# A change to a kernel

A Trainium2 kernel in raw Bass. Each change is traced through the code before it is run; then its result is given, and at the end why.

## The inputs

From the reference program:

~~~python
kernel_name = 'mk_recurrent_d1_jaxref_r8_442af5'
~~~

The reference program's inputs, by name, type and shape:

~~~text
L0_attn_x: float32 [2, 1024, 512]
L0_attn_Wq: float32 [512, 512]
L0_attn_Wkv: float32 [512, 256]
L0_attn_Wo: float32 [512, 512]
L0_attn_bo: float32 [512]
L0_ffn_gate_w: float32 [1376, 512]
L0_ffn_up_w: float32 [1376, 512]
L0_ffn_down_w: float32 [512, 1376]
L0_ffn_gate_a: float32 [16, 512]
L0_ffn_gate_b: float32 [1376, 16]
L0_ffn_up_a: float32 [16, 512]
L0_ffn_up_b: float32 [1376, 16]
L0_ffn_down_a: float32 [16, 1376]
L0_ffn_down_b: float32 [512, 16]
~~~

## The kernel

This version passes the check below. Parts that the changes do not touch are left out, as marked.

~~~python
from contextlib import ExitStack
from itertools import accumulate
import concourse.bass as bass
from concourse import mybir
F32 = mybir.dt.float32
F32R = mybir.dt.float32r
BF16 = mybir.dt.bfloat16
ACT = mybir.ActivationFunctionType
ALU = mybir.AluOpType
AX = mybir.AxisListType
P = 128
C = 512
LOWEST = -3.0e38
DMA = 16
B, T, D, F, R = 2, 1024, 512, 1376, 16
H, G = 32, 8
HD, REP = D // H, H // G
TOK = B * T
KT = D // P
NCH, TT = TOK // C, C // P
# ... lines 21 to 24 left out
NBLK = H * HD // P + 1
N = B * G
QT = T // P
ROWS = 3 * HD
AUG = ROWS + 2
# ... lines 30 to 37 left out
NJ = len(JOBS)
# ... lines 39 to 45 left out
UNITS = [[(qt, 0, P * (qt + 1), 0, True) for qt in range(4)], []]
for _qt in range(4, QT):
    UNITS[1] += [(_qt, 0, 512, 0, False), (_qt, 512, P * (_qt - 3), 1, True)]
UNIT = [(2 * pair + odd, a, spec) for a in range(2) for pair in range(REP // 2) for spec in UNITS[a] for odd in range(2)]
NU = len(UNIT)
NU_A = REP * len(UNITS[0])
S_BANKS, ST_BANKS = 3, 2
STREAM = []
for _g in range(N):
    for _w in range(NU):
        STREAM.append(("unit", NU * _g + _w))
        if _w == NU_A + 1:
            STREAM.append(("turn", 2 * _g))
        if _w == 1 and _g:
# ... lines 60 to 66 stand in the diff
STORE_O = [16, 4]
LOAD_SUMS = [20, 8]
INVERT = [24, 12]
# ... lines 70 to 98 stand in the diff
        yield "fold", 0, i
    for h in range(NH):
        for c in range(NCH):
            yield "hidden", h, c
            if c == 1:
# ... lines 104 to 106 left out
                yield "proj", *AFTER[SOON + h]
# ... lines 108 to 115 left out
KEYS = list(bank_order())
NUMBER = {key: u for u, key in enumerate(KEYS)}
NUMBER_STEPS = dict(zip(KEYS, accumulate(STEPS[kind] for kind, *_ in KEYS)))
TOTAL = sum(STEPS[kind] for kind, *_ in NUMBER)
LEAD = sum(STEPS[kind] for (kind, *_), u in NUMBER.items() if u <= NUMBER["proj", 1, 0])
EARLY = NUMBER_STEPS["fold", 0, 1] - FIRST_HIDDEN - LEAD
# ... lines 122 to 131 stand in the diff
        prior[kind, a, b] = sorted({last[n] for n in used} - {None})
        for n in used:
            last[n] = u
    return places, prior
BANKS, PRIOR = bank_places()
def interleave(attention, background, background_first=False):
    done = 0
    while done < LEAD:
        done += next(background)
    if not background_first:
        next(attention)
    for slot in range(SLOTS * (N + 1) + LAST_SLOTS):
# ... lines 144 to 161 left out
    for kind, n in STREAM:
# ... lines 163 to 176 left out
def layer(nc, x, Wq, Wkv, Wo, bo, gate_w, up_w, down_w, low_a, low_b, low_a_down, low_b_down, out):
# ... lines 178 to 182 left out
    with ExitStack() as ctx:
        def sbuf(stack, name, shape, dt=F32):
            return stack.enter_context(nc.sbuf_tensor(name, shape, dt))
# ... lines 186 to 189 left out
        def sem(name):
            return ctx.enter_context(nc.semaphore(name))
# ... lines 192 to 200 left out
        neg = sbuf(ctx, "neg_max", [P, REP, QT])
        neg_pad = sbuf(ctx, "neg_pad", [P, 2, REP * QT])
        neg_parts = neg_pad[:, :, :].rearrange("p a (h j t) -> p a h j t", h=REP, j=2)
        neg_rows = sbuf(ctx, "neg_rows", [REP * QT, 2, P])
        sums = sbuf(ctx, "sums", [P, 2, C // 32])
        inv = sbuf(ctx, "inv", [P, 2, C // 32])
# ... lines 207 to 209 left out
        with ExitStack() as first:
            xh = sbuf(first, "x_hi", [P, NCH, KT, C], F32R)
            xl = sbuf(first, "x_lo", [P, NCH, KT, C], F32R)
            wqh = sbuf(first, "wq_hi", [P, KT, H * HD], F32R)
            wq, wql = in_place(first, "wq", [P, KT, H * HD], "_lo")
# ... lines 215 to 221 stand in the diff
                small = sbuf(own, "small", [P, 5, TT])
                wkv = sbuf(own, "wkv", [P, KT, G, 2, HD])
                wkh = sbuf(own, "wk_hi", [P, KT, G, HD], F32R)
                wkl = sbuf(own, "wk_lo", [P, KT, G, HD], F32R)
            with ExitStack() as own:
                with ExitStack() as brief:
                    a_raw = sbuf(brief, "low_a_raw", [LR, 2, D])
                gs = sbuf(own, "gate", [P, C])
                th, hid_h = in_place(own, "tanh", [P, 2, C], "_hid_hi")
                a_gu = sbuf(own, "low_a", [LR, 2, D], F32R)
                with ExitStack() as brief:
                    b_raw = sbuf(brief, "low_b_raw", [LR, 2, F])
                wh = sbuf(own, "w_hi", [P, 2, 2, KT, P], F32R)
# ... lines 235 to 252 left out
        sb_ = [psum(f"s{i}") for i in range(S_BANKS)]
        st = [psum(f"st{i}") for i in range(ST_BANKS)]
        ob = psum("o")
        bank = [psum(f"bank{i}") for i in range(2)]
# ... lines 257 to 260 left out
        zero_stored = sem("zero_stored")
# ... lines 262 to 265 left out
        wq_landed = sem("wq_landed")
        wk_hi = sem("wk_hi_done")
        wk_lo = sem("wk_lo_done")
        wq_hi = sem("wq_hi")
        wq_lo = sem("wq_lo")
        x_landed = [sem(f"x_landed{i}") for i in range(2)]
        x0_landed = [sem(f"x0_landed{t}") for t in range(TT)]
        ln = sem("ln_step")
# ... lines 274 to 280 stand in the diff
        v_copied = sem("v_copied")
        v_stored = [sem(f"v_stored{i}") for i in range(2)]
        low_landed = sem("low_landed")
# ... lines 284 to 307 left out
        cl_done = sem("cl_done")
        r1_done = sem("r1_done")
        r2_done = sem("r2_done")
# ... lines 311 to 316 stand in the diff
        m_step = sem("m_step")
        m_split = sem("m_split")
        m_turned = sem("m_turned")
# ... lines 320 to 332 left out
        out_tiles = out.rearrange("b t d -> (b t) d").rearrange("(n p) d -> n p d", p=P)
        q_dram = s["q"].rearrange("b h r t -> (b h) r t")
        k_dram = s["k"].rearrange("g b j e t -> (g b) (j e) t")
# ... lines 336 to 342 stand in the diff
            return PROJECTED.index((c, blk))
# ... lines 344 to 350 stand in the diff
            src = low_b_down if n == 3 else low_a_down[:, 512 * n:512 * n + BT_COLS[n]]
            return ring[0:LR, (RAW_LOW + n) % 8, 0:src.shape[-1]], src
        def low_down_split(n):
            return bT_d if n == 3 else a_d[:, 512 * n:512 * n + BT_COLS[n]]
        def head_rows(h, n):
            return slice(64 * (h % 2), 64 * (h % 2) + n)
        block = ctx.enter_context(nc.Block())
        @block.gpsimd
        def _(pool):
# ... lines 360 to 374 left out
            def attention():
                for i, n in rounds():
                    j, h = divmod(n, REP)
                    if 0 <= i < N and h == REP - 1 and DIAGONAL[j]:
                        job = NJ * i + j
                        pool.wait_ge(exp_done, REP * (job + 1))
                        for col in DIAGONAL[j]:
                            blk = prob[:, job % 3, :, col:col + P]
# ... lines 383 to 393 left out
            def low_hidden(h, c):
                hp, n = rows[h], NCH * h + c
                pool.wait_ge(hid_hi, n + 1)
                pool.wait_ge(hid_done, n + 1)
                pool.tensor_tensor(hid_l[0:hp, n % 2], hid[0:hp, n % 2], hid_h[0:hp, n % 2], ALU.subtract)\
                    .then_inc(hid_lo, 1)
# ... lines 400 to 407 stand in the diff
                        yield at - done
                        done = at
                        if h or c:
                            low_hidden(*divmod(NCH * h + c - 1, NCH))
                        yield STEPS["hidden"] - KT
                        done += STEPS["hidden"] - KT
# ... lines 414 to 437 left out
        @block.sync
        def _(sp):
            def load_x(c):
# ... lines 441 to 446 stand in the diff
                sp.wait_ge(p_lo, n + 1)
                hi = ph[:, n % 2].bitcast(F32)
                lo = pl[:, n % 2].bitcast(F32)
                if blk < KEYS_BLOCK:
                    dst = s["q"][b, blk * (P // HD):(blk + 1) * (P // HD), 0:ROWS, t0:t0 + C]\
                        .rearrange("h (j e) t -> h j e t", j=3)
                    parts = (hi, hi, lo)
                else:
                    dst = s["k"][:, b, :, :, t0:t0 + C]
                    parts = (hi, lo, hi)
                for j, part_ in enumerate(parts):
                    sp.dma_start(dst[:, j], part_).then_inc(p_stored[n % 2], DMA)
            def store_value(c):
                b, t0 = divmod(c * C, T)
                sp.wait_ge(v_copied, c + 1)
# ... lines 462 to 469 stand in the diff
                elif before >= RAW_LOW:
                    sp.wait_ge(low_lo, 2 + before - RAW_LOW + 1)
                elif before >= 0:
                    wait_filled(sp, ("fold", *divmod(before, 2)))
                if n < RAW_LOW:
                    h, i = divmod(n, 2)
                    dst, src = ring[0:rows[h], n % 8], raw_weights[i][h * P:h * P + rows[h]]
                elif n < RAW_DOWN:
                    dst, src = low_down_piece(n - RAW_LOW)
                else:
                    h = n - RAW_DOWN
                    dst = ring[:, n % 8].rearrange("p (k h) -> p k h", k=KT)[:, :, 0:rows[h]]
                    src = down_w.rearrange("(k p) h -> p k h", p=P)[:, :, h * P:h * P + rows[h]]
                sp.dma_start(dst, src).then_inc(raw_landed[n % 8], DMA)
# ... lines 484 to 492 left out
            def load_hidden(t):
                if t >= 2:
                    wait_filled(sp, ("down", t - 2, 0))
                else:
                    sp.wait_ge(zero_stored, (B + 2) * DMA)
# ... lines 498 to 514 left out
                sp.dma_start(rr[:, t % 3], s["r"][b, a, :, t0:t0 + P].rearrange("(o g k) n -> o g k n", o=1, k=KT)
                             .to_broadcast((HD, G, KT, P))).then_inc(c_landed[t % 3], DMA)
                sp.dma_start(xt[:, t % 3], x_tiles[t]).then_inc(c_landed[t % 3], DMA)
            def store_out(t):
# ... lines 519 to 544 stand in the diff
                for i in range(2):
                    yield STEPS["fold"]
                    load_more_raw(i)
                for h in range(NH):
# ... lines 549 to 590 left out
            def attention():
                for i, n in rounds():
                    if n == LOAD and i + 1 < N:
                        g = i + 1
                        blk = g % G // 2
                        newest = max(projection(c, part_) for c, part_ in (
# ... lines 597 to 614 stand in the diff
                    for p in entries_due(i, n):
                        kind, m = STREAM[p]
                        if kind == "turn":
                            g, a = divmod(m, 2)
                            sp.wait_ge(m_copied, m + 1)
                            for h in range(REP):
                                r0 = 64 * (h % 2) + ROWS
                                sp.dma_start(q[r0:r0 + 2, g % 2, h // 2, C * a:C * (a + 1)].bitcast(F32)
                                             .rearrange("r (a n) -> r a n", n=P),
                                             neg_rows[QT * h:QT * (h + 1), a, :]).then_inc(m_landed[a], DMA)
                    for a in range(2):
                        g = i - a
                        if 0 <= g < N:
                            if n == STORE_O[a]:
                                sp.wait_ge(o_copied, 2 * g + a + 1)
                                sp.dma_start(s["o"][g // G, a].rearrange("r (g h) n -> g h r n", h=REP)[g % G],
                                             o_sb[:, a]).then_inc(o_stored[a], DMA)
                            if n == LOAD_SUMS[a]:
                                sp.wait_ge(o_stored[a], DMA * (g + 1))
                                sp.dma_start(sums[:, a], s["o"][g // G, a, HD, REP * (g % G):REP * (g % G + 1)]
                                             .rearrange("h (s n) -> (h s) n", s=32)).then_inc(sums_landed[a], DMA)
                            if n == STORE_INV[a]:
                                sp.wait_ge(inv_done, 2 * g + a + 1)
                                sp.dma_start(s["r"][g // G, a, REP * (g % G):REP * (g % G + 1)]
                                             .rearrange("h (s n) -> (h s) n", s=32), inv[:, a])\
                                    .then_inc(r_stored[a], DMA)
# ... lines 641 to 649 stand in the diff
                sp.dma_start(s["q"][b, :, ROWS:, :].rearrange("h r (a n) -> h (r a) n", n=C), prob[:, 0, 0])\
                    .then_inc(zero_stored, DMA)
            for j in range(2):
                sp.dma_start(s["hid"][j, FULL, rows[-1]:].rearrange("p (a n) -> (p a) n", n=C), prob[:, 0, 0])\
                    .then_inc(zero_stored, DMA)
            sp.wait_ge(const, 4)
            for a in range(2):
                for h in range(2):
                    r0 = 64 * h + ROWS
# ... lines 659 to 664 left out
        def _(pe):
            def take_bank(key):
                for u in PRIOR[key]:
                    for read in read_out(*KEYS[u]):
                        pe.wait_ge(*read)
                return bank_of(key)
            def turn_x(c, kt):
                pe.wait_ge(xn_ready, c + 1)
                out_ = take_bank(("turn", c, kt))
                for t in range(TT):
                    mm = pe.transpose(out_[:, t * P:(t + 1) * P], x_in[:, c % 2, t, kt * P:(kt + 1) * P], ident[:, :])
# ... lines 676 to 684 stand in the diff
                for kt in range(KT):
                    if blk < KEYS_BLOCK:
                        lh, ll = (w[:, kt, blk * P:(blk + 1) * P] for w in (wqh, wql))
                    else:
                        lh, ll = (w[:, kt].rearrange("p g e -> p (g e)") for w in (wkh, wkl))
                    mm = matmul_hi_lo(pe, out_[:, :], lh, ll, xh[:, c, kt], xl[:, c, kt], kt == 0, kt == KT - 1)
                    if kt == KT - 1:
# ... lines 692 to 701 stand in the diff
                    yield 1
            def fold(h, i):
                n = 2 * h + i
# ... lines 705 to 707 left out
                out_ = take_bank(("fold", h, i))
                for kt in range(KT):
                    pe.matmul(out_[:, kt * P:kt * P + hp], ring[0:hp, n % 8, kt * P:(kt + 1) * P], ident[0:hp, 0:hp],
                              is_transpose=True, start=kt == 0, stop=False, skip_group_check=True)
                yield 1
                for kt in range(KT):
                    mm = pe.matmul(out_[:, kt * P:kt * P + hp], a_gu[:, i, kt * P:(kt + 1) * P],
                                   bT[:, i, h * P:h * P + hp], start=False, stop=kt == KT - 1, skip_group_check=True)
                mm.then_inc(filled, 1)
                yield 1
            def hidden(h, c):
# ... lines 719 to 722 left out
                for cross in range(2):
                    if cross:
                        pe.wait_ge(crossed, NCH * h + c + 1)
                    for kt in range(KT):
                        for w_, x_ in ((wh, xh), (wl, xh), (wh, xl)):
                            for odd in range(2):
                                i = odd ^ cross
                                half = head_rows(odd, HALF_ROWS)
                                mm = pe.matmul(bank[i][0:hp, :], w_[half, h % 2, i, kt, 0:hp], x_[half, c, kt],
                                               start=not cross and kt == 0 and w_ is wh and x_ is xh,
                                               stop=cross == 1 and kt == KT - 1 and x_ is xl)
                        if kt == KT - 1:
                            mm.then_inc(filled if cross else crossed, 1)
                        yield 1
            def fold_down(h):
# ... lines 738 to 741 left out
                out_ = take_bank(("down_fold", h, 0))
# ... lines 743 to 750 left out
            def down(t):
                pe.wait_ge(d_lo, NH)
                pe.wait_ge(hin_landed[t % 2], DMA * (t // 2 + 1))
                out_ = take_bank(("down", t, 0))
                for h in range(NH):
                    hp = rows[h]
                    mm = matmul_hi_lo(pe, out_[:, :], hin[0:hp, t % 2, 0, h], hin[0:hp, t % 2, 1, h], dh[0:hp, h], dl[0:hp, h],
                                      h == 0, h == NH - 1)
                    if h == NH - 1:
                        mm.then_inc(filled, 1)
                    yield 1
            def output(t):
                pe.wait_ge(wo_lo, KT)
                pe.wait_ge(cl_done, t + 1)
                out_ = take_bank(("out", t, 0))
                for kb in range(KT):
                    mm = matmul_hi_lo(pe, out_[:, :], ch[:, t % 3, kb], cl[:, t % 3, kb], woh[:, kb], wol[:, kb],
                                      kb == 0, kb == KT - 1)
                    if kb == KT - 1:
                        mm.then_inc(filled, 1)
# ... lines 771 to 785 stand in the diff
                    yield from fold(0, i)
                for h in range(NH):
                    for c in range(NCH):
                        yield from hidden(h, c)
                        if c == 1:
                            if h + 1 < NH:
                                for i in range(2):
                                    yield from fold(h + 1, i)
                            yield from project(*AFTER[SOON + h])
                for h in range(NH):
                    yield from fold_down(h)
                for t in range(NT):
                    yield from down(t)
                    if 1 <= t <= NT // 2:
                        yield from output(t - 1)
                for t in range(NT // 2, NT):
                    yield from output(t)
            def wait_score_bank(p):
                if p >= S_BANKS:
                    kind, n = STREAM[p - S_BANKS]
                    pe.wait_ge(s_read if kind == "unit" else m_copied, n + 1)
# ... lines 807 to 816 stand in the diff
                for odd in range(2):
                    half = head_rows(odd, HALF_ROWS)
                    pe.matmul(sb_[(p + odd) % S_BANKS][:, 0:wd], q[half, g % 2, h // 2, qt * P:(qt + 1) * P],
                              k[half, g % 2, k0:k0 + wd], start=True, stop=True).then_inc(s_done, 1)
            def turn_max(n):
                p = POSITION["turn", n]
                pe.wait_ge(m_split, n + 1)
                wait_score_bank(p)
                pe.transpose(sb_[p % S_BANKS][0:REP * QT, 0:P], neg_pad[:, n % 2], ident[:, :]).then_inc(m_turned, 1)
            def scores_t(i, n):
                j, h = divmod(n, REP)
                at = SLOTS * i + n
                if h == 0 and (j == 0 or HALF[j] > HALF[j - 1]):
                    pe.wait_ge(m_landed[HALF[j]], REP * DMA * (i + 1))
                if at >= ST_BANKS:
                    pe.wait_ge(exp_done, at)
                for kt, q0, q1, col in JOBS[j]:
                    for odd in range(2):
                        half = head_rows(odd, HALF_ROWS)
                        mm = pe.matmul(st[odd][:, col:col + q1 - q0], k[half, i % 2, kt * P:(kt + 1) * P],
                                       q[half, i % 2, h // 2, q0:q1], start=True, stop=True)
                        if kt == JOBS[j][-1][0]:
                            mm.then_inc(st_done, 1)
            def context(job):
# ... lines 841 to 843 left out
                else:
                    pe.wait_ge(exp_done, REP * (job + 1))
# ... lines 846 to 849 left out
                for kt, q0, q1, col in JOBS[j]:
                    for h in range(REP):
                        mm = pe.matmul(ob[32 * h:32 * h + 2 * HD, q0 % C:q0 % C + q1 - q0],
# ... lines 853 to 855 left out
                mm.then_inc(pv_done, 1)
            def attention():
                for i, n in rounds():
                    if 0 <= i < N and n % 2 == 0:
                        scores_t(i, n)
                    for p in entries_due(i, n):
                        kind, m = STREAM[p]
                        if kind == "turn":
                            turn_max(m)
                        elif m % 2 == 0:
                            score_pair(m)
                    j, h = divmod(n, REP)
                    last = NJ * i + j - 1
                    if h == CONTEXT and 0 <= last < NJ * N:
                        for back in TOGETHER.get(last % NJ, []):
                            context(last - last % NJ + back)
                    yield
            interleave(attention(), background())
        @block.scalar
        def _(act):
# ... lines 876 to 886 stand in the diff
                wait_filled(act, key)
                if n >= 2:
                    act.wait_ge(p_stored[n % 2], 3 * DMA * (n // 2))
                nc.scalar.activation(ph[:, n % 2], bank_of(key)[:, :], ACT.Copy).then_inc(p_hi, 1)
            def copy_value(c):
                key = ("value", c, 0)
                wait_filled(act, key)
                if c >= 2:
                    act.wait_ge(v_stored[c % 2], DMA)
                nc.scalar.activation(vs[:, c % 2].rearrange("p g t e -> p t g e"),
                                     bank_of(key)[:, :].rearrange("p (t g e) -> p t g e", t=TT, g=G),
                                     ACT.Copy).then_inc(v_copied, 1)
            def split_low():
                act.wait_ge(low_landed, 2 * DMA)
                nc.scalar.activation(a_gu[:, :, :], a_raw[:, :, :], ACT.Copy).then_inc(low_hi, 1)
                nc.scalar.activation(bT[:, :, :], b_raw[:, :, :], ACT.Copy).then_inc(low_hi, 1)
            def split_low_down(n):
# ... lines 904 to 907 left out
                nc.scalar.activation(low_down_split(n), low_down_piece(n)[0], ACT.Copy).then_inc(low_hi, 1)
            def split_weight(h, i):
                key = ("fold", h, i)
                hp = rows[h]
                wait_filled(act, key)
                nc.scalar.activation(wh[:, h % 2, i, :, 0:hp],
                                     bank_of(key)[:, :].rearrange("p (k h) -> p k h", k=KT)[:, :, 0:hp],
                                     ACT.Copy).then_inc(w_hi, 1)
            def read_gate(h, c):
                key = ("hidden", h, c)
                hp = rows[h]
                n = NCH * h + c
                wait_filled(act, key)
                if n:
                    act.wait_ge(up_read, n)
                nc.scalar.activation(gs[0:hp], bank[0][0:hp, :], ACT.Copy, scale=0.5).then_inc(gate_copied, 1)
                if n >= 2:
                    act.wait_ge(hid_stored[n % 2], 2 * DMA * (n // 2))
                nc.scalar.activation(th[0:hp, n % 2], bank[0][0:hp, :], ACT.Tanh, scale=0.5).then_inc(gate_read, 1)
            def split_down(h):
                key = ("down_fold", h, 0)
                wait_filled(act, key)
                nc.scalar.activation(dh[0:rows[h], h], bank_of(key)[0:rows[h], :], ACT.Copy).then_inc(d_hi, 1)
            def split_wo(kb):
                act.wait_ge(wo_landed, 2 * DMA)
                nc.scalar.activation(woh[:, kb], wo[:, kb], ACT.Copy).then_inc(wo_hi, 1)
            def split_hidden(n):
                hp = rows[n // NCH]
                act.wait_ge(hid_done, n + 1)
                nc.scalar.activation(hid_h[0:hp, n % 2], hid[0:hp, n % 2], ACT.Copy).then_inc(hid_hi, 1)
            def tanh_y(t):
                key = ("down", t, 0)
                wait_filled(act, key)
                if t:
                    act.wait_ge(y_done, t)
                nc.scalar.activation(yt[:, :], bank_of(key)[:, :], ACT.Tanh, scale=0.5).then_inc(yt_done, 1)
            def split_context(t):
# ... lines 945 to 947 left out
                nc.scalar.activation(ch[:, t % 3], cr[:, t % 3], ACT.Copy).then_inc(ch_done, 1)
            def background():
                root(0)
                act.wait_ge(wk_landed, DMA)
# ... lines 952 to 974 stand in the diff
                split_low()
                for i in range(2):
                    yield STEPS["fold"]
# ... lines 978 to 1027 left out
            def copy_max(n):
                g, a = divmod(n, 2)
                act.wait_ge(m_turned, n + 1)
                if g:
                    act.wait_ge(m_landed[a], REP * DMA * g)
                nc.scalar.activation(neg_rows[:, a], sb_[POSITION["turn", n] % S_BANKS][0:REP * QT, 0:P],
                                     ACT.Copy).then_inc(m_copied, 1)
            def copy_context(g, a):
# ... lines 1036 to 1040 left out
                nc.scalar.activation(o_sb[:, a], ob[:, :], ACT.Copy).then_inc(o_copied, 1)
            def attention():
                for i, n in rounds():
                    if 0 <= i < N:
                        exponential(i, n)
                    for p in entries_due(i, n):
                        kind, m = STREAM[p]
# ... lines 1048 to 1055 left out
        def _(dve):
            def layernorm(c):
                base, sl = 8 * c, c % 2
                def step(n, ins):
                    ins.then_inc(ln, 1)
                    dve.wait_ge(ln, base + n + 1)
                if c:
                    dve.wait_ge(x_landed[sl], DMA * ((c + 1) // 2))
                for t in range(TT):
                    if c == 0:
                        dve.wait_ge(x0_landed[t], DMA)
                    ins = dve.bn_stats(stats[:, t], x_in[:, sl, t])
                step(0, ins)
                for t in range(TT):
                    ins = dve.bn_aggr(mv[:, t], stats[:, t])
                step(1, ins)
                ve, std, y, a, r = (small[:, n] for n in range(5))
                step(2, dve.tensor_scalar(ve, mv[:, :, 1], 1e-5, None, ALU.add))
                dve.wait_ge(std_ready, c + 1)
                step(3, dve.reciprocal(y, std))
                step(4, dve.tensor_tensor(a, y, y, ALU.mult))
                step(5, dve.tensor_tensor(r, a, ve, ALU.mult))
                step(6, dve.tensor_scalar(a, r, -0.5, 1.5, ALU.mult, ALU.add))
                step(7, dve.tensor_tensor(r, y, a, ALU.mult))
                for t in range(TT):
                    ins = dve.tensor_scalar(x_in[:, sl, t], x_in[:, sl, t], mv[:, t, 0:1], r[:, t:t + 1],
                                            ALU.subtract, ALU.mult)
# ... lines 1083 to 1089 stand in the diff
                dve.wait_ge(p_hi, n + 1)
                dve.tensor_tensor(pl[:, n % 2], bank_of(key)[:, :], ph[:, n % 2], ALU.subtract).then_inc(p_lo, 1)
            def low_of_low():
                at = slice(BESIDE_ROWS, 2 * BESIDE_ROWS)
                dve.wait_ge(low_hi, 1)
                dve.tensor_tensor(a_gu[at], a_raw[at], a_gu[at], ALU.subtract).then_inc(low_lo, 1)
                at = slice(2 * BESIDE_ROWS, 3 * BESIDE_ROWS)
                dve.wait_ge(low_hi, 2)
                dve.tensor_tensor(bT[at], b_raw[at], bT[at], ALU.subtract).then_inc(low_lo, 1)
            def low_of_low_down(n):
                at = slice(2 * BESIDE_ROWS, 3 * BESIDE_ROWS) if n == 3 else slice(BESIDE_ROWS, 2 * BESIDE_ROWS)
                dst = low_down_split(n)[at]
                dve.wait_ge(low_hi, 2 + n + 1)
                dve.tensor_tensor(dst, low_down_piece(n)[0][at], dst, ALU.subtract).then_inc(low_lo, 1)
            def low_weight(h, i):
                key = ("fold", h, i)
                hp = rows[h]
                dve.wait_ge(w_hi, 2 * h + i + 1)
                dve.tensor_tensor(wl[:, h % 2, i, :, 0:hp],
                                  bank_of(key)[:, :].rearrange("p (k h) -> p k h", k=KT)[:, :, 0:hp],
                                  wh[:, h % 2, i, :, 0:hp], ALU.subtract).then_inc(w_lo, 1)
            def read_up(h, c):
# ... lines 1112 to 1116 left out
                elif n == 0:
                    for i in range(2):
                        dve.wait_ge(v_stored[i], DMA * NCH // 2)
                dve.wait_ge(gate_copied, n + 1)
                dve.tensor_tensor(hid[0:hp, n % 2], bank[1][0:hp, :], gs[0:hp], ALU.mult).then_inc(up_read, 1)
            def low_down(h):
                key = ("down_fold", h, 0)
                hp = rows[h]
                dve.wait_ge(d_hi, h + 1)
                dve.tensor_tensor(dl[0:hp, h], bank_of(key)[0:hp, :], dh[0:hp, h], ALU.subtract).then_inc(d_lo, 1)
            def low_wo(kb):
                dve.wait_ge(wo_hi, kb + 1)
                dve.tensor_tensor(wol[:, kb], wo[:, kb], woh[:, kb], ALU.subtract).then_inc(wo_lo, 1)
            def gate_y(t):
                key = ("down", t, 0)
# ... lines 1132 to 1139 left out
            def combine(t):
                key = ("out", t, 0)
                wait_filled(dve, key)
                if t:
                    dve.wait_ge(r2_done, t)
                dve.tensor_tensor(r1[:, :], bank_of(key)[:, :], bias[:, :], ALU.add).then_inc(r1_done, 1)
                dve.wait_ge(r1_done, t + 1)
                dve.wait_ge(y_done, t + 1)
                dve.scalar_tensor_tensor(out=ring[:, t % 8], in0=r1[:, :], scalar=0.5, in1=ring[:, t % 8],
# ... lines 1149 to 1174 stand in the diff
                low_of_low()
                for i in range(2):
                    yield STEPS["fold"]
# ... lines 1178 to 1230 left out
            def split_max(g, a):
                n = 2 * g + a
                tiles = slice(4 * a, 4 * a + 4)
                dve.wait_ge(s_read, NU * g + (NU if a else NU_A))
# ... lines 1235 to 1240 left out
                dve.tensor_tensor(neg_parts[:, a, :, 1].bitcast(F32R), neg[:, :, tiles], neg_parts[:, a, :, 0],
                                  ALU.subtract).then_inc(m_split, 1)
# ... lines 1243 to 1247 left out
            def attention():
                for i, n in rounds():
                    for p in entries_due(i, n):
                        kind, m = STREAM[p]
# ... lines 1252 to 1287 left out
~~~

## The check

Each version is built for the chip and then run in the instruction-level simulator with its race detector on. The run must end, and the outputs must be finite and agree with the reference within bounds. A version can fail by a data race, a semaphore race, a deadlock, NaN or inf, wrong values, a read of memory that it has not written, or a refusal by the build. The simulator fills memory that was never written with NaN and refuses most reads of bytes that still belong to an earlier tile. The race detector takes semaphore waits and drains, with what follows from them, as order. Queue order serves between TensorE's matmuls and transposes, except in the row-tile case below; on another engine it does not order a compute instruction's write after an earlier compute instruction's read, whatever the distance. It also counts as data races, when nothing orders them, two engines on one PSUM bank and 32-partition quadrant, reads included; two matmuls from different row tiles of one tiling mode into one bank and quadrant; and two Pool instructions in which different Q7 cores both read or both write the same 16 partitions, the cores being counted from each operand's start partition. A wait on an engine's compute instruction covers its earlier compute instructions. Most reads of SBUF or PSUM bytes last written under another tensor's name are refused, padding included.

## Change 1, to the kernel above

~~~diff
--- before.py
+++ after.py
@@ -60,7 +60,7 @@
             STREAM.append(("turn", 2 * _g - 1))
 STREAM.append(("turn", 2 * N - 1))
 POSITION = {entry: p for p, entry in enumerate(STREAM)}
-LOAD = 1
+LOAD, LOAD_V = 1, 19
 FIRST_UNIT, UNIT_SLOTS = 6, 39
 CONTEXT = 2
 COPY_O = [15, 3]
@@ -70,29 +70,31 @@
 STORE_INV = [25, 13]
 LAST_SLOTS = 16
 KEYS_BLOCK = NBLK - 1
-BESIDE = [(0, 0), (1, 0), (0, 1)]
-AFTER = [(1, 1), (0, 2), (1, 2), (0, 3), (1, 3)] + [(c, blk) for blk in range(NBLK - 1) for c in (2, 3)]
-PROJECTED = []
-for _c in range(NCH):
-    PROJECTED += [(_c, KEYS_BLOCK)] + BESIDE[_c:_c + 1]
-PROJECTED += AFTER
+LEADING = [(c, blk) for c in range(2) for blk in (KEYS_BLOCK, 0)]
+BESIDE = {2: (0, 1), 3: (1, 1)}
+AFTER = [(0, 2), (1, 2), (0, 3), (1, 3)] + [(c, blk) for blk in range(NBLK - 1) for c in (2, 3)]
+PROJECTED = LEADING + [p for c in BESIDE for p in (BESIDE[c], (c, KEYS_BLOCK))] + AFTER
 RAW_LOW, RAW_DOWN = 2 * NH, 2 * NH + 4
 RAWS = RAW_DOWN + NH
 STEPS = dict(turn=1, proj=KT, value=TT, fold=2, hidden=2 * KT, down_fold=2, down=NH, out=KT)
 FIRST_HIDDEN = 6
-SOON = 2
+SOON = 1
 NORMALISE_AT, ROUND_AT, LOWER_AT = 2, 4, 6
 WO_STEPS = 2
 def bank_order():
-    for k in range(KT):
-        yield "turn", 0, k
-    for c in range(NCH):
+    for c in range(2):
+        for k in range(KT):
+            yield "turn", c, k
+    for c, blk in LEADING:
+        yield "proj", c, blk
+    for c in range(2):
+        yield "value", c, 0
+    for c in BESIDE:
+        for k in range(KT):
+            yield "turn", c, k
+        yield ("proj", *BESIDE[c])
         yield "proj", c, KEYS_BLOCK
         yield "value", c, 0
-        if c + 1 < NCH:
-            for k in range(KT):
-                yield "turn", c + 1, k
-            yield ("proj", *BESIDE[c])
     for c, blk in AFTER[:SOON]:
         yield "proj", c, blk
     for i in range(2):
@@ -122,10 +124,12 @@
 MIDDLE = SLOTS * N
 TAIL = TOTAL - LEAD - EARLY - MIDDLE
 def bank_places():
-    last, turn, places, prior = [None, None], 0, {}, {}
+    last, turn, places, prior = [None] * 8, 0, {}, {}
     for u, (kind, a, b) in enumerate(KEYS):
         if kind == "hidden":
             used = (0, 1)
+        elif u < 8:
+            used = (u,)
         else:
             used, turn = (turn,), 1 - turn
         places[kind, a, b] = used
@@ -215,7 +219,7 @@
             ph = sbuf(first, "proj_hi", [P, 2, C], F32R)
             pl = sbuf(first, "proj_lo", [P, 2, C], F32R)
             with ExitStack() as own:
-                xT = sbuf(own, "xT", [P, KT, C])
+                xT = sbuf(own, "xT", [P, 2, KT, C])
                 vs = sbuf(own, "v_sb", [P, 2, G, TT, HD])
                 stats = sbuf(own, "stats", [P, TT, 6])
                 mv = sbuf(own, "mean_var", [P, TT, 2])
@@ -274,7 +278,9 @@
         std_ready = sem("std_ready")
         xn_ready = sem("xn_ready")
         xT_hi = sem("xT_hi")
+        xT_copied = sem("xT_copied")
         xT_lo = sem("xT_lo")
+        xT_lo_late = sem("xT_lo_late")
         p_hi = sem("p_hi")
         p_lo = sem("p_lo")
         p_stored = [sem(f"p_stored{i}") for i in range(2)]
@@ -311,6 +317,7 @@
         r3_done = sem("r3_done")
         out_stored = [sem(f"out_stored{i}") for i in range(8)]
         loaded = [[sem(f"loaded{i}_{pair}") for pair in range(2)] for i in range(2)]
+        first_loaded = [sem(f"first_loaded{pair}") for pair in range(2)]
         v_loaded = [sem(f"v_loaded{i}") for i in range(3)]
         s_done = sem("s_done")
         s_read = sem("s_read")
@@ -336,7 +343,7 @@
         v_dram = s["v"].rearrange("g b p t e -> (g b) p t e")
         raw_weights = (gate_w, up_w)
         def bank_of(key):
-            return bank[BANKS[key][0]]
+            return (*bank, *sb_, *st, ob)[BANKS[key][0]]
         def wait_filled(engine, key):
             engine.wait_ge(filled, NUMBER[key] + 1)
         def projection(c, blk):
@@ -344,7 +351,7 @@
         def read_out(kind, a, b):
             if kind == "hidden":
                 return (gate_read, NCH * a + b + 1), (up_read, NCH * a + b + 1)
-            return dict(turn=(xT_hi, KT * a + b + 1), proj=(p_lo, (kind == "proj" and projection(a, b)) + 1), value=(v_copied, a + 1),
+            return dict(turn=(xT_copied, KT * a + b + 1), proj=(p_lo, (kind == "proj" and projection(a, b)) + 1), value=(v_copied, a + 1),
                         fold=(w_lo, 2 * a + b + 1), down_fold=(d_lo, a + 1), down=(y_done, a + 1),
                         out=(r1_done, a + 1))[kind],
         def low_down_piece(n):
@@ -400,8 +407,24 @@
             def low_context(t):
                 pool.wait_ge(ch_done, t + 1)
                 pool.tensor_tensor(cl[:, t % 3], cr[:, t % 3], ch[:, t % 3], ALU.subtract).then_inc(cl_done, 1)
+            def low_x(c, kt):
+                pool.wait_ge(xT_copied, KT * c + kt + 1)
+                pool.tensor_tensor(xl[:, c, kt], xT[:, c % 2, kt], xh[:, c, kt], ALU.subtract).then_inc(xT_lo_late, 1)
+            def low_query_weights(blk):
+                cols = slice(blk * P, (blk + 1) * P)
+                pool.wait_ge(wq_hi, blk + 1)
+                pool.tensor_tensor(wql[:, :, cols], wq[:, :, cols], wqh[:, :, cols], ALU.subtract).then_inc(wq_lo, 1)
             def background():
+                pool.wait_ge(wk_hi, 1)
+                pool.tensor_tensor(wkl[:, :, :, :], wkv[:, :, :, 0], wkh[:, :, :, :], ALU.subtract).then_inc(wk_lo, 1)
+                for blk in range(NBLK - 1):
+                    low_query_weights(blk)
                 done = 0
+                for c in BESIDE:
+                    for kt in range(KT):
+                        yield NUMBER_STEPS["turn", c, kt] - done
+                        done = NUMBER_STEPS["turn", c, kt]
+                        low_x(c, kt)
                 for h in range(NH):
                     for c in range(NCH):
                         at = NUMBER_STEPS["hidden", h, c] - STEPS["hidden"] + KT
@@ -441,6 +464,15 @@
                 if c >= 2:
                     wait_filled(sp, ("turn", c - 2, KT - 1))
                 sp.dma_start(x_in[:, c % 2], x_rows[c]).then_inc(x_landed[c % 2], DMA)
+            def load_first():
+                for a in range(2):
+                    sp.wait_ge(p_stored[a], 3 * DMA)
+                sp.wait_ge(zero_stored, DMA * (B + 2))
+                for h in range(2):
+                    sp.dma_start(k[head_rows(h, ROWS), 0, 0:C].bitcast(F32), k_dram[0][:, 0:C]).then_inc(first_loaded[0], DMA)
+                for h in range(REP):
+                    sp.dma_start(q[head_rows(h, AUG), 0, h // 2, 0:C].bitcast(F32), q_dram[h][:, 0:C])\
+                        .then_inc(first_loaded[h // 2], DMA)
             def store_projection(c, blk):
                 n = projection(c, blk)
                 b, t0 = divmod(c * C, T)
@@ -462,8 +494,8 @@
                 sp.dma_start(s["v"][:, b].rearrange("g p t e -> p g t e")[:, :, t0 // P:t0 // P + TT],
                              vs[:, c % 2]).then_inc(v_stored[c % 2], DMA)
             def load_raw(n):
-                if n == 0:
-                    wait_filled(sp, ("turn", NCH - 1, KT - 1))
+                if n in (0, 4):
+                    wait_filled(sp, ("turn", 2 + n // 4, KT - 1))
                 before = n - 8
                 if before >= RAW_DOWN:
                     wait_filled(sp, ("down_fold", before - RAW_DOWN, 0))
@@ -519,26 +551,32 @@
                 sp.wait_ge(r3_done, t + 1)
                 sp.dma_start(out_tiles[t], ring[:, t % 8]).then_inc(out_stored[t % 8], DMA)
             def background():
-                yield KT * STEPS["turn"]
-                load_x(2)
-                for c in range(NCH):
+                for c in range(2):
+                    yield KT * STEPS["turn"]
+                    load_x(2 + c)
+                for c, blk in LEADING:
+                    yield STEPS["proj"]
+                    store_projection(c, blk)
+                    if (c, blk) == (0, 0):
+                        load_first()
+                for c in range(2):
+                    yield STEPS["value"]
+                    store_value(c)
+                for c in BESIDE:
+                    yield KT * STEPS["turn"]
+                    for n in range(4 * (c - 2), 4 * (c - 2) + 4):
+                        load_raw(n)
+                    yield STEPS["proj"]
+                    store_projection(*BESIDE[c])
                     yield STEPS["proj"]
                     store_projection(c, KEYS_BLOCK)
                     yield STEPS["value"]
                     store_value(c)
-                    if c + 1 < NCH:
-                        yield KT * STEPS["turn"]
-                        if c + 3 < NCH:
-                            load_x(c + 3)
-                        yield STEPS["proj"]
-                        store_projection(*BESIDE[c])
                 for i in range(2):
                     sp.wait_ge(v_stored[i], DMA * NCH // 2)
                 sp.wait_ge(xn_ready, NCH)
                 sp.dma_start(a_raw[:, :, :], low_a).then_inc(low_landed, DMA)
                 sp.dma_start(b_raw[:, :, :], low_b).then_inc(low_landed, DMA)
-                for n in range(8):
-                    load_raw(n)
                 for c, blk in AFTER[:SOON]:
                     yield STEPS["proj"]
                     store_projection(c, blk)
@@ -597,18 +635,21 @@
                             (2 * (g // G), blk), (2 * (g // G) + 1, blk), (2 * (g % 2) + 1, KEYS_BLOCK)))
                         for a in range(2):
                             sp.wait_ge(p_stored[a], 3 * DMA * len(range(a, newest + 1, 2)))
-                        for a in range(2):
-                            sp.wait_ge(v_stored[a], DMA * (g % 2 + 1))
                         if g < 2:
                             sp.wait_ge(zero_stored, DMA * (B + 2))
                         else:
                             sp.wait_ge(st_done, SLOTS * (g - 1))
+                        cols = slice(0, T) if g else slice(C, T)
                         for h in range(2):
-                            sp.dma_start(k[head_rows(h, ROWS), g % 2].bitcast(F32), k_dram[g])\
+                            sp.dma_start(k[head_rows(h, ROWS), g % 2, cols].bitcast(F32), k_dram[g][:, cols])\
                                 .then_inc(loaded[g % 2][0], DMA)
                         for h in range(REP):
-                            sp.dma_start(q[head_rows(h, AUG), g % 2, h // 2].bitcast(F32), q_dram[REP * g + h])\
+                            sp.dma_start(q[head_rows(h, AUG), g % 2, h // 2, cols].bitcast(F32), q_dram[REP * g + h][:, cols])\
                                 .then_inc(loaded[g % 2][h // 2], DMA)
+                    if n == LOAD_V and i + 1 < N:
+                        g = i + 1
+                        for a in range(2):
+                            sp.wait_ge(v_stored[a], DMA * (g % 2 + 1))
                         if g >= 3:
                             sp.wait_ge(pv_done, NJ * (g - 2))
                         sp.dma_start(v[:, g % 3, :, 0], v_dram[g]).then_inc(v_loaded[g % 3], DMA)
@@ -641,9 +682,9 @@
                     yield
             for t in range(TT):
                 sp.dma_start(x_in[:, 0, t], x_tiles[t]).then_inc(x0_landed[t], DMA)
+            load_x(1)
             sp.dma_start(wkv[:, :, :, :, :].rearrange("p k g a e -> p k (g a e)"),
                          Wkv.rearrange("(k p) n -> p k n", p=P)).then_inc(wk_landed, DMA)
-            load_x(1)
             sp.dma_start(wq[:, :, :], Wq.rearrange("(k p) n -> p k n", p=P)).then_inc(wq_landed, DMA)
             sp.wait_ge(zero_made, 1)
             for b in range(B):
@@ -676,9 +717,12 @@
                 mm.then_inc(filled, 1)
                 yield STEPS["turn"]
             def project(c, blk):
-                pe.wait_ge(xT_lo, KT * (c + 1))
+                if c < 2:
+                    pe.wait_ge(xT_lo, KT * (c + 1))
+                else:
+                    pe.wait_ge(xT_lo_late, KT * (c - 1))
                 if blk < KEYS_BLOCK:
-                    pe.wait_ge(wq_lo, 1)
+                    pe.wait_ge(wq_lo, blk + 1)
                 else:
                     pe.wait_ge(wk_lo, 1)
                 out_ = take_bank(("proj", c, blk))
@@ -692,10 +736,11 @@
                         mm.then_inc(filled, 1)
                     yield 1
             def value(c):
+                pe.wait_ge(xT_copied, KT * (c + 1))
                 out_ = take_bank(("value", c, 0))
                 for t in range(TT):
                     for kt in range(KT):
-                        mm = pe.matmul(out_[:, t * P:(t + 1) * P], xT[:, kt, t * P:(t + 1) * P],
+                        mm = pe.matmul(out_[:, t * P:(t + 1) * P], xT[:, c % 2, kt, t * P:(t + 1) * P],
                                        wkv[:, kt, :, 1], start=kt == 0, stop=kt == KT - 1)
                     if t == TT - 1:
                         mm.then_inc(filled, 1)
@@ -771,15 +816,19 @@
                     yield 1
             def background():
                 pe.wait_ge(id_made, 2)
-                for kt in range(KT):
-                    yield from turn_x(0, kt)
-                for c in range(NCH):
+                for c in range(2):
+                    for kt in range(KT):
+                        yield from turn_x(c, kt)
+                for c, blk in LEADING:
+                    yield from project(c, blk)
+                for c in range(2):
+                    yield from value(c)
+                for c in BESIDE:
+                    for kt in range(KT):
+                        yield from turn_x(c, kt)
+                    yield from project(*BESIDE[c])
                     yield from project(c, KEYS_BLOCK)
                     yield from value(c)
-                    if c + 1 < NCH:
-                        for kt in range(KT):
-                            yield from turn_x(c + 1, kt)
-                        yield from project(*BESIDE[c])
                 for c, blk in AFTER[:SOON]:
                     yield from project(c, blk)
                 for i in range(2):
@@ -807,10 +856,13 @@
             def score_pair(n):
                 g, w = divmod(n, NU)
                 h, a, (qt, k0, wd, _, _) = UNIT[w]
-                if a == 0 and w % (NU_A // 2) == 0:
+                if g == 0 and a == 0 and w % (NU_A // 2) == 0:
+                    pe.wait_ge(first_loaded[h // 2], (2 if h else 4) * DMA)
+                elif w % (NU_A // 2) == 0 if g and a == 0 else not g and (w - NU_A) % ((NU - NU_A) // 2) == 0:
                     pe.wait_ge(loaded[g % 2][h // 2], (2 if h else 4) * DMA * (g // 2 + 1))
                 if n == 0:
                     pe.wait_ge(ones_put, 4 * DMA)
+                    pe.wait_ge(xT_copied, 2 * KT)
                 p = POSITION["unit", n]
                 for odd in range(2):
                     wait_score_bank(p + odd)
@@ -876,11 +928,20 @@
             def root(c):
                 act.wait_ge(ln, 8 * c + 3)
                 nc.scalar.activation(small[:, 1], small[:, 0], ACT.Sqrt).then_inc(std_ready, 1)
-            def copy_x(c, kt):
+            def round_x(c, kt):
                 key = ("turn", c, kt)
                 wait_filled(act, key)
-                nc.scalar.activation(xT[:, kt], bank_of(key)[:, :], ACT.Copy)
                 nc.scalar.activation(xh[:, c, kt], bank_of(key)[:, :], ACT.Copy).then_inc(xT_hi, 1)
+            def copy_x(c, kt):
+                if c >= 2:
+                    wait_filled(act, ("value", c - 2, 0))
+                else:
+                    act.wait_ge(xT_lo, KT * c + kt + 1)
+                nc.scalar.activation(xT[:, c % 2, kt], bank_of(("turn", c, kt))[:, :], ACT.Copy).then_inc(xT_copied, 1)
+            def round_query_weights(blk):
+                cols = slice(blk * P, (blk + 1) * P)
+                act.wait_ge(wq_landed, DMA)
+                nc.scalar.activation(wqh[:, :, cols], wq[:, :, cols], ACT.Copy).then_inc(wq_hi, 1)
             def split_projection(c, blk):
                 key = ("proj", c, blk)
                 n = projection(c, blk)
@@ -952,23 +1013,39 @@
                 nc.scalar.activation(wkh[:, :, :, :], wkv[:, :, :, 0], ACT.Copy).then_inc(wk_hi, 1)
                 for kt in range(KT):
                     yield STEPS["turn"]
+                    round_x(0, kt)
+                root(1)
+                round_query_weights(0)
+                for kt in range(KT):
+                    yield STEPS["turn"]
+                    round_x(1, kt)
+                for kt in range(KT):
                     copy_x(0, kt)
-                root(1)
-                act.wait_ge(wq_landed, DMA)
-                nc.scalar.activation(wqh[:, :, :], wq[:, :, :], ACT.Copy).then_inc(wq_hi, 1)
-                for c in range(NCH):
+                for c, blk in LEADING:
+                    if c == 1 and blk == KEYS_BLOCK:
+                        for kt in range(KT):
+                            copy_x(1, kt)
+                    yield STEPS["proj"]
+                    split_projection(c, blk)
+                root(2)
+                for blk in range(1, NBLK - 1):
+                    round_query_weights(blk)
+                for c in range(2):
+                    yield STEPS["value"]
+                    copy_value(c)
+                for c in BESIDE:
+                    for kt in range(KT):
+                        yield STEPS["turn"]
+                        round_x(c, kt)
+                        copy_x(c, kt)
+                    if c == 2:
+                        root(3)
+                    yield STEPS["proj"]
+                    split_projection(*BESIDE[c])
                     yield STEPS["proj"]
                     split_projection(c, KEYS_BLOCK)
                     yield STEPS["value"]
                     copy_value(c)
-                    if c + 1 < NCH:
-                        for kt in range(KT):
-                            yield STEPS["turn"]
-                            copy_x(c + 1, kt)
-                        if c + 2 < NCH:
-                            root(c + 2)
-                        yield STEPS["proj"]
-                        split_projection(*BESIDE[c])
                 for c, blk in AFTER[:SOON]:
                     yield STEPS["proj"]
                     split_projection(c, blk)
@@ -1083,7 +1160,7 @@
                 ins.then_inc(xn_ready, 1)
             def low_x(c, kt):
                 dve.wait_ge(xT_hi, KT * c + kt + 1)
-                dve.tensor_tensor(xl[:, c, kt], xT[:, kt], xh[:, c, kt], ALU.subtract).then_inc(xT_lo, 1)
+                dve.tensor_tensor(xl[:, c, kt], bank_of(("turn", c, kt))[:, :], xh[:, c, kt], ALU.subtract).then_inc(xT_lo, 1)
             def low_projection(c, blk):
                 key = ("proj", c, blk)
                 n = projection(c, blk)
@@ -1149,26 +1226,25 @@
                                          op0=ALU.mult, op1=ALU.mult).then_inc(r2_done, 1)
             def background():
                 layernorm(0)
-                dve.wait_ge(wk_hi, 1)
-                dve.tensor_tensor(wkl[:, :, :, :], wkv[:, :, :, 0], wkh[:, :, :, :], ALU.subtract).then_inc(wk_lo, 1)
-                for kt in range(KT):
-                    yield STEPS["turn"]
-                    low_x(0, kt)
                 layernorm(1)
-                dve.wait_ge(wq_hi, 1)
-                dve.tensor_tensor(wql[:, :, :], wq[:, :, :], wqh[:, :, :], ALU.subtract).then_inc(wq_lo, 1)
-                for c in range(NCH):
+                for c in range(2):
+                    for kt in range(KT):
+                        yield STEPS["turn"]
+                        low_x(c, kt)
+                for c, blk in LEADING:
+                    yield STEPS["proj"]
+                    low_projection(c, blk)
+                layernorm(2)
+                yield 2 * STEPS["value"]
+                for c in BESIDE:
+                    yield KT * STEPS["turn"]
+                    if c == 2:
+                        layernorm(3)
+                    yield STEPS["proj"]
+                    low_projection(*BESIDE[c])
                     yield STEPS["proj"]
                     low_projection(c, KEYS_BLOCK)
                     yield STEPS["value"]
-                    if c + 1 < NCH:
-                        for kt in range(KT):
-                            yield STEPS["turn"]
-                            low_x(c + 1, kt)
-                        if c + 2 < NCH:
-                            layernorm(c + 2)
-                        yield STEPS["proj"]
-                        low_projection(*BESIDE[c])
                 for c, blk in AFTER[:SOON]:
                     yield STEPS["proj"]
                     low_projection(c, blk)
~~~

### Trace

1. Hunks in order.
   - Constants: `LOAD_V = 19`, `LEADING`, `BESIDE`, `AFTER`, `PROJECTED`, `SOON = 1`, a new `bank_order`.
   - `bank_places`: the first 8 keys take banks 0..7, and `bank_of` maps them onto `bank`, `sb_`, `st`, `ob`.
   - `xT` doubles to two slots.
   - New semaphores: `xT_copied`, `xT_lo_late`, `first_loaded`.
   - `read_out` for a turn names `xT_copied`.
   - Pool takes the low parts of wk, wq (per block) and x for c = 2, 3.
   - SP: `load_first`, new `background`, `load_raw` earlier, K/Q load split by columns, V load moved, `load_x(1)` earlier.
   - PE: changed waits and order. ACT: `round_x`/`copy_x` split, wq per block. DVE: `low_x` reads PSUM, new order.

2. Counts. `LEADING` = (0,4),(0,0),(1,4),(1,0), indices 0-3. `BESIDE` interleaved gives (0,1)=4, (2,4)=5, (1,1)=6, (3,4)=7. `AFTER` has 4+8=12 entries, so 20 = 5 blocks x 4 chunks with none repeated. NH = 11 (1376 = 10*128+96), and SOON+NH = 12 = len(AFTER); before it was 2+11 = 13. ACT, DVE, PE and SP all walk this order, so p_hi, p_lo and p_stored follow `projection`.

3. PSUM. The tuple `(*bank, *sb_, *st, ob)` has 2+3+2+1 = 8 entries. turn(0,0..3) use 0..3 and turn(1,0..3) use 4..7. From u=8 the banks alternate 0, 1: proj(0,4) follows turn(0,0) and waits `xT_copied` 1; proj(0,0) waits 2; proj(1,4) waits p_lo 1; value(0) in bank 0 waits p_lo 3; value(1) waits p_lo 4; turn(2,0) waits v_copied 1; turn(2,2) waits xT_copied 9.
   Can two engines meet in one turn bank? For c<2, ACT rounds and increments xT_hi, DVE's `low_x` waits xT_hi and increments xT_lo, and `copy_x` waits `xT_lo, KT * c + kt + 1`. The reads are a chain, and xT_copied is its end. For c>=2 both reads are ACT's, and Pool reads only SBUF, so it stays off PSUM as the Trainium skill requires.

4. Attention takes banks 2..7. Which wait guards the first score? `if n == 0: ... pe.wait_ge(xT_copied, 2 * KT)` = 8, the last being turn(1,3) in `ob`. `scores_t` needs m_landed, which follows the scores, and `context` comes later on PE. All three are behind that wait.

5. Deadlock in the lead. DVE now does layernorm(1) before low_x(0,0). It needs std_ready 2 from root(1), which ACT reaches after round_x(0,*); those need only filled, that is xn_ready 1. ACT then rounds turn(1,*), which needs xn_ready 2, and waits in copy_x(0,*) for xT_lo 1..4, which DVE gives. PE's proj(0,4) waits xT_lo 4, wk_lo 1 and xT_copied 1. copy_x(1,*) sits after split (0,0) and waits xT_lo 5..8, available without it. No cycle.
   `small` and `mv` reused: root(1) waits ln 11, past layernorm(0)'s reciprocal; mv is rewritten only after the step-0 wait, which covers the earlier DVE reads.

6. layernorm(2), (3) against root. Both engines reach 24 after the last LEADING yield, so layernorm(2) and root(2) fall at the same background count. DVE then yields 8+4 to 36; ACT yields 4, 4, 1, 1, 1, 1 to 36 and does root(3) there. The counts match. x_landed[0] >= 16 is load_x(2), x_landed[1] >= 32 is load_x(3); both are issued after filled of turn(c,3).

7. xT slots. copy_x(2) overwrites slot 0 after `wait_filled(act, ("value", c - 2, 0))`. The other early readers are gone, since DVE reads the bank now. Pool's low_x(2) waits xT_copied 9..12; that ACT instruction follows round_x, so xh is covered. PE's project(2) waits xT_lo_late 4 and project(3) 8; `KT * (c - 1)` agrees. value(c) waits xT_copied 4(c+1).

8. Pool weights. wk: Pool waits wk_hi 1. wq: `wq_hi, blk + 1`, then it writes wql over wq's bytes for the same 128 columns; ACT's reading of that block is done, and other blocks are other bytes. PE waits `wq_lo, blk + 1`. All four blocks precede Pool's first yield, and block 3 needs only ACT after root(2). The first yield is 24+8+1 = 33, and ACT's copy_x(2,0) falls after 33 as well.

9. Reuse of the `own` space. xT grows 8 to 16 KiB, so vs moves to 16..20 KiB and wkv to about 20..24 under the second stack, whose printed b_raw, wh and w_lo-like buffers lie there. Does any tenant write too early? SP waits v_stored 32 on both and xn_ready 4 before a_raw/b_raw. v_stored implies value(3), which on PE follows project(3,4), hence Pool's last low_x and all wkl reads. ACT waits low_landed and DVE waits low_hi before their tenants. Covered at any address. The total space cannot be formed from printed lines; the two stacks overlay each other, and the second is already about 26 KiB by wl if wl has wh's shape.

10. `load_raw` moved up. n=0..3 waits turn(2,3), n=4..7 waits turn(3,3). This suits ring sharing x_in: 8 pieces of 2 KiB against two slots of four, slot 0 last read by turn(2) and slot 1 by turn(3). The declaration is left out. raw counts are unchanged.

11. `load_first`. p_stored[0], [1] >= 48: only stores 0 and 1 are issued on SP by then, so no other increment can meet the wait. They hold (0,4) and (0,0), the keys and queries of columns 0:512; zero_stored 64 covers the augmented rows. first_loaded[0] gets 2+2 DMAs = 64, [1] gets 32, matching `(2 if h else 4) * DMA`.
    Units: NU_A = 16, NU = 48. For g=0: w=0 and 8 wait first_loaded; the conditional then fires at w=16 (h=0) and 32 (h=2) for `loaded[0]`, before any column past 512 is read. For g>0, a=0 it fires at w=0, 8 as before; a=1 adds none. The g=0 load takes C:T, disjoint from load_first, with unchanged counts for g=2.
    Could the maxima rows be overwritten by a late zero load? m_copied 1 follows scores that waited both first_loaded; m_copied 2 follows those that waited loaded.

12. SP order at LOAD, i=-1: newest is 3, so it waits p_stored 96; store 3 is the pending background item, exactly as before, and EARLY rises from 30 to 42. A fourth store on a parity needs ACT's own p_stored wait first, so no partial count serves. LOAD_V at slot 19 waits v_stored 16; stores of values 0, 1 come at 28 and 32, about 8 steps into 42 over one round. copy_value(2) itself waits v_stored 16, so value 2's store cannot fill the count. SLOTS and lines 144-161 are left out. For g=1, newest is 7, issued before the folds. pv_done for V reuse is only checked later.

13. Weighing. No printed line shows a fault. The riskiest access is the borrowed attention banks, closed by `pe.wait_ge(xT_copied, 2 * KT)`; next is Pool's read of xT before the space is reused, closed by `xT_lo_late` ahead of value(3). Remaining doubt rests on unseen allocation and slot pacing. A pass is expected.

Verdict before the run: it passes the check (chance of passing: 80 in 100).

### Result

The version passed the check. It also gave the right result on a Trainium2 chip.

## Why change 1 passed

A near version failed with a data race:

~~~text
PsumBankConflict: PSUM bank conflict (core 0): DVE READ(bank0) and the earlier Activation READ(bank0) both use PSUM bank 6, partitions 0-31, and nothing orders them: the earlier instruction is Activation instruction #9 and engine DVE is only synchronized with Activation instructions through #7.
Prior Instruction I-9464 : ACT Activation out=[dt.float32@xT_set:[[4096, 128], [1, 512]]] in=[dt.float32@bank0_set:[[512, 128], [1, 512]], 0, 1, 0] func=ActivationFunctionType.Copy  update:S[xT_copied]++1
[cut]
~~~

From that version to this one:

~~~diff
--- before.py
+++ after.py
@@ -352,6 +352,4 @@
             if kind == "hidden":
                 return (gate_read, NCH * a + b + 1), (up_read, NCH * a + b + 1)
-            if kind == "turn" and a < 2:
-                return (xT_copied, KT * a + b + 1), (xT_lo, KT * a + b + 1)
             return dict(turn=(xT_copied, KT * a + b + 1), proj=(p_lo, (kind == "proj" and projection(a, b)) + 1), value=(v_copied, a + 1),
                         fold=(w_lo, 2 * a + b + 1), down_fold=(d_lo, a + 1), down=(y_done, a + 1),
@@ -938,4 +936,6 @@
                 if c >= 2:
                     wait_filled(act, ("value", c - 2, 0))
+                else:
+                    act.wait_ge(xT_lo, KT * c + kt + 1)
                 nc.scalar.activation(xT[:, c % 2, kt], bank_of(("turn", c, kt))[:, :], ACT.Copy).then_inc(xT_copied, 1)
             def round_query_weights(blk):
@@ -1018,16 +1018,17 @@
                 round_query_weights(0)
                 for kt in range(KT):
-                    copy_x(0, kt)
-                for kt in range(KT):
                     yield STEPS["turn"]
                     round_x(1, kt)
                 for kt in range(KT):
-                    copy_x(1, kt)
-                for blk in range(1, NBLK - 1):
-                    round_query_weights(blk)
+                    copy_x(0, kt)
                 for c, blk in LEADING:
+                    if c == 1 and blk == KEYS_BLOCK:
+                        for kt in range(KT):
+                            copy_x(1, kt)
                     yield STEPS["proj"]
                     split_projection(c, blk)
                 root(2)
+                for blk in range(1, NBLK - 1):
+                    round_query_weights(blk)
                 for c in range(2):
                     yield STEPS["value"]
~~~

The easiest break was the turn banks of chunks 0 and 1. They now have three readers: `round_x` on ACT, `low_x` on DVE, which takes `bank_of(("turn", c, kt))` instead of `xT`, and `copy_x` on ACT. The rule is in the message: two engines' reads of one PSUM bank and partitions with nothing ordering them are a conflict. The Trainium skill's PSUM page agrees: reads against reads collide too, per bank and 32-partition quadrant.

`act.wait_ge(xT_lo, KT * c + kt + 1)` keeps it right. With DVE's wait on `xT_hi` it makes a chain: round, subtract, copy.

The near version lacked that wait. Both readers followed `round_x`, but not each other. Its two-semaphore `read_out` made PE wait for both before reusing the bank; it did not separate the readers. The message shows an ACT copy from `bank0_set` into `xT_set` incrementing `xT_copied`, and a later DVE read. Likely these are `copy_x(0, 0)` and `low_x(0, 0)`. Counting printed ACT instructions from 1 puts `root(1)` at #7 and `copy_x(0, 0)` at #9, and DVE's last ACT wait before `low_x` on that path is `std_ready`.

With the chain, `xT_copied` alone ends both engines' reads, so the shorter `read_out` and PE's `pe.wait_ge(xT_copied, 2 * KT)` suffice. For chunks 2 and 3 only ACT reads the bank.

The trace in hindsight. Step 3 decided it: it asked whether ACT and DVE could meet in a turn bank and closed that with the `xT_lo` wait, the line the near version lacks. Step 4 rightly carried the same chain to the score banks, and step 5 showed that the added wait makes no cycle. No step's conclusion is false here, but step 12 names the fourth store on a parity, where the third is the first that could fill a count of 96 early; the third too waits for `p_stored` in `split_projection`. The recounts hold: 20 projections, `LEAD` 24, `EARLY` 42, 16 and 48 units, 64 and 32 on `first_loaded`. Steps 9, 10 and 12 leaned on left-out lines for the space total, the `ring` layout and slot pacing; the pass settles that this build fits and ends. The chip run gave the right result; the near version on a chip is not run.

To carry over. When a second engine's read moves from an SBUF copy to the PSUM bank itself, look for a wait that orders it against every other engine's read of that bank; waiting for the same producer, or guarding only the bank's reuse, is not enough.
